# A change to a kernel

A Trainium2 kernel in raw Bass. Each change is traced through the code before it is run; then its result is given, and at the end why.

## The inputs

The reference program's inputs, by name, type and shape:

~~~text
x: float32 [8, 100, 512]
ctx_1024: float32 [8, 722, 512]
mask_BxS2_bk0: bool [8, 722]
L0_ffn_gate: float32 [512, 16]
L0_ffn_W1: float32 [16, 512, 1024]
L0_ffn_b1: float32 [16, 1024]
L0_ffn_W2: float32 [16, 1024, 512]
L0_ffn_b2: float32 [16, 512]
L1_xattn_ln_x_g: float32 [512]
L1_xattn_ln_x_b: float32 [512]
L1_xattn_ln_l_g: float32 [512]
L1_xattn_ln_l_b: float32 [512]
L1_xattn_q_gamma: float32 [64]
L1_xattn_k_gamma: float32 [64]
L1_xattn_W_q: float32 [512, 512]
L1_xattn_W_kv: float32 [512, 1024]
L1_xattn_W_out: float32 [512, 512]
L1_xattn_b_out: float32 [512]
L1_ffn_Wg: float32 [4, 512]
L1_ffn_bg: float32 [4]
L1_ffn_Wi: float32 [2048, 512]
L1_ffn_Wo: float32 [512, 2048]
L1_ffn_A: float32 [4, 4, 512]
L1_ffn_B: float32 [4, 2048, 4]
~~~

## The kernel

This version passes the check below. Parts that the changes do not touch are left out, as marked.

~~~python
import numpy as np
import concourse.bass as bass
from concourse import mybir
from contextlib import ExitStack
FP32 = mybir.dt.float32
BF16 = mybir.dt.bfloat16
I32 = mybir.dt.int32
U32 = mybir.dt.uint32
ALU = mybir.AluOpType
ACT = mybir.ActivationFunctionType
AX = mybir.AxisListType.X
B, S, D = 8, 100, 512
C = 722
P = 128
# ... lines 15 to 17 left out
NB = P // B
BL = -(-C // NB)
SK = 2
ST = S + SK * (NB - 1)
BIG = 1e30
EPS = 1e-5
def allocator(nc, ctx):
# ... lines 25 to 29 left out
    def sb(name, shape, dt=FP32):
        return ctx.enter_context(nc.sbuf_tensor(name, shape, dt))
    def pb(name, shape):
# ... lines 33 to 35 left out
        bank = ctx.enter_context(nc.psum_tensor(name, [P, 512], FP32))[0:shape[0], 0:n]
# ... lines 37 to 41 left out
def make_linker(eng, sem):
    def link(ins):
        sem[1] += 1
        ins.then_inc(sem[0], 1)
        eng.wait_ge(sem[0], sem[1])
    return link
def distances(nc, io, res):
    ctx = ExitStack()
    with ctx:
        sb, pb, sem = allocator(nc, ctx)
# ... lines 52 to 55 left out
        mv = sb("mv_a", [S, B, 2])
# ... lines 57 to 68 left out
        x_in, rows_in, id0, id1, on = sem("x_in"), [sem(f"rows_in{b}") for b in range(B)], sem("id0"), sem("id1"), sem("ones_set")
# ... lines 70 to 106 left out
        def _(dve):
# ... lines 108 to 114 left out
            for b in range(B):
                ins = dve.bn_aggr(mv[:, b, :], stats[:, b, :])
            link(ins)
            dve.tensor_scalar(rstd[:, :], mv[:, :, 1], EPS, None, ALU.add).then_inc(var_ok, 1)
            dve.wait_ge(st_ok, 1)
            link(dve.reciprocal(rstd[:, :], rstd[:, :]))
            for b in range(B):
                dve.tensor_scalar(xl[:, b, :], x_sb[:, b, :], mv[:, b, 0:1], rstd[:, b:b + 1],
                                  ALU.subtract, ALU.mult).then_inc(xl_ok, 1)
            for b in range(B):
                dve.wait_ge(tp_ok, b + 1)
                dve.tensor_scalar(xlT[:, :, b * S:(b + 1) * S], tp[b % 2][:, :, 0:S], -2.0, None, ALU.mult).then_inc(xt_ok, 1)
# ... lines 127 to 133 left out
                    dve.wait_ge(ds_ok, b - 1)
                for t in range(CT):
                    if t % TPT == 0:
                        dve.wait_ge(pd_ok, 2 * b + t // TPT + 1)
                    r, q = CR[t], t % TPT
                    ins = dve.scalar_tensor_tensor(d2[0:r, b % 2, t, :], pd[t // TPT][0:r, q * S:(q + 1) * S],
                                                   aa[0:r, b * CT + t:b * CT + t + 1], bb[0:r, b * S:(b + 1) * S],
                                                   ALU.add, ALU.add)
                    if q == TPT - 1:
                        ins.then_inc(d2_ok, 1)
                dve.wait_ge(d2_ok, 2 * b + 2)
                dve.tensor_scalar(d2[:, b % 2, :, :], d2[:, b % 2, :, :], 0.0, None, ALU.max).then_inc(rs_ok, 1)
        def roots(act, b):
            act.wait_ge(rs_ok, b + 1)
            if b >= 2:
                act.wait_ge(ds_out[b % 2], 32 * (b // 2))
            act.activation(ds[:, b % 2, :, :], d2[:, b % 2, :, :], ACT.Sqrt).then_inc(ds_ok, 1)
        @block.scalar
        def _(act):
            act.wait_ge(var_ok, 1)
            act.activation(rstd[:, :], rstd[:, :], ACT.Sqrt).then_inc(st_ok, 1)
            n = 0
            for g in range(2):
                act.wait_ge(xt_ok, 4 * g + 4)
                act.activation(xlq[:, :, g * 400:(g + 1) * 400], xlT[:, :, g * 400:(g + 1) * 400], ACT.Square,
                               scale=0.5).then_inc(xq_ok, 1)
            act.wait_ge(res["z0"], 1)
            for b in range(B):
                act.wait_ge(rows_in[b], 32)
                for t in range(CT):
                    if n:
                        act.wait_ge(aa_ok, n)
                    r = CR[t]
                    act.activation(sqj[0:r, :], ctx_rows[0:r, b * CT + t, :], ACT.Square,
                                   accum_out=aa[0:r, b * CT + t:b * CT + t + 1]).then_inc(aa_ok, 1)
                    n += 1
                if b >= 1:
                    roots(act, b - 1)
            roots(act, B - 1)
        @block.tensor
        def _(pe):
            pe.wait_ge(id1, 1)
            pe.wait_ge(on, 1)
            for b in range(B):
                pe.wait_ge(xl_ok, b + 1)
                if b >= 2:
                    pe.wait_ge(xt_ok, b - 1)
                for k in range(KD):
                    ins = pe.transpose(tp[b % 2][:, k, 0:S], xl[:, b, k * P:(k + 1) * P], ident[0:S, 0:S])
                ins.then_inc(tp_ok, 1)
            for g in range(2):
                pe.wait_ge(xq_ok, g + 1)
                for k in range(KD):
                    ins = pe.matmul(pbb[g][:, 0:400], ones[:, :], xlq[:, k, g * 400:(g + 1) * 400], start=k == 0, stop=k == KD - 1)
                ins.then_inc(bb_mm, 1)
            for b in range(B):
                pe.wait_ge(ct_in[b % 2], 16 * (b // 2 + 1))
                for t in range(CT):
                    r, q = CR[t], t % TPT
                    if q == 0 and b >= 1:
                        pe.wait_ge(d2_ok, 2 * b + t // TPT - 1)
                    for k in range(KD):
                        ins = pe.matmul(pd[t // TPT][0:r, q * S:(q + 1) * S], cT[b % 2][:, k, t * P:t * P + r],
                                        xlT[:, k, b * S:(b + 1) * S], start=k == 0, stop=k == KD - 1)
                    if q == TPT - 1:
                        ins.then_inc(pd_ok, 1)
def warp(nc, io, res):
    ctx = ExitStack()
    with ctx:
        sb, pb, sem = allocator(nc, ctx)
        cost_mem = sb("cost_mem", [P, (BL + 2) * ST])
        cost = cost_mem[:, 0:BL * ST].rearrange("p (a s) -> p a s", s=ST)
        path = cost_mem[:, 0:(BL + 2) * ST // 2].bitcast(BF16).rearrange("p (a s) -> p a s", s=ST)
        rise = cost_mem[:, (BL + 2) * ST // 2:(BL + 2) * ST].bitcast(BF16).rearrange("p (a s) -> p a s", s=ST)
        reach_mem = sb("reach_mem", [P, (BL + 2) * ST])
        reach = reach_mem[:, 0:(BL + 1) * (ST + 1)].rearrange("p (a s) -> p a s", s=ST + 1)
        reach_up = sb("reach_up", [P, BL + 1, ST + 1])
        path_down = reach_up[:, :, :].rearrange("p a s -> p (a s)")[:, 0:BL * ST // 2 + 1].bitcast(BF16)[:, 0:BL * ST].rearrange("p (a s) -> p a s", s=ST)
        step_min = sb("step_min", [P, BL])
        topcol = sb("topcol", [P, 1])
# ... lines 214 to 223 stand in the diff
        scanned, handed, scanned_r, handed_r = sem("scanned"), sem("handed"), sem("scanned_r"), sem("handed_r")
        topped, least, flowed, summed = sem("topped"), sem("least"), sem("flowed"), sem("summed")
        p_out, zero_set, z_out = sem("p_out"), sem("zero_set"), sem("z_out")
        turned, row_out = sem("turned"), sem("row_out")
        zero = sb("zero", [P, D])
# ... lines 229 to 245 stand in the diff
                             res["dist"][:, k * BL:k * BL + r, :]).then_inc(c_in, 16)
            sp.wait_ge(zero_set, 1)
            for t in range(SLOT_TILES):
                sp.dma_start(res["xg"][t * P:(t + 1) * P, :], zero[:, :]).then_inc(z_out, 16)
                sp.dma_start(res["yg"][t * P:(t + 1) * P, :], zero[:, :]).then_inc(z_out, 16)
            sp.wait_ge(row_out, BL)
            for k in range(NB):
                r = BL if k < NB - 1 else last_rows
                sp.dma_start(res["path"][:, k * BL:k * BL + r, :],
                             path_down[k * B:(k + 1) * B, 0:r, SK * k:SK * k + S]).then_inc(p_out, 16)
            sp.wait_ge(p_out, 16 * NB)
# ... lines 257 to 262 stand in the diff
            pool.memset(down[:, :], 0.0).then_inc(k_set, 1)
            pool.memset(up[:, :], 0.0).then_inc(k_set, 1)
            pool.memset(lastrow[:, :], 0.0).then_inc(k_set, 1)
            pool.wait_ge(k_set, 6)
            pool.affine_select(out=lastrow[:, :], in_=lastrow[:, :], compare_op=ALU.is_gt, fill=1.0, base=P - B,
                               pattern=[[0, 1]], channel_multiplier=-1).then_inc(k2_set, 1)
            pool.memset(reach[0:B, 0, 0:1], 0.0).then_inc(k2_set, 1)
            pool.memset(topcol[0:B, :], BIG).then_inc(k2_set, 1)
            pool.affine_select(out=down[:, :], in_=down[:, :], compare_op=ALU.not_equal, fill=1.0, base=B,
# ... lines 272 to 290 stand in the diff
            def hand(s, u):
                pe.wait_ge(scanned, s + 1)
                pe.matmul(ph[u][:, 0:1], down[:, :], reach[:, BL, s + 1:s + 2], start=True, stop=True).then_inc(handed, 1)
            for s in range(ST - SK):
                hand(s, s % U)
            def hand_back(n, s, u):
                pe.wait_ge(scanned_r, n + 1)
                pe.matmul(ph[u][:, 0:1], up[:, :], path[:, BL + 1, s:s + 1], start=True, stop=True).then_inc(handed_r, 1)
            for n in range(ST - SK):
                hand_back(n, ST - 1 - n, n % U)
# ... lines 301 to 360 stand in the diff
SLOT_TILES = B * S * TOPK // P + E_N
XT = B * S
def layernorm_stats(link, dve, src, stats, mv, n):
    for i in range(n):
        ins = dve.bn_stats(stats[:, i, :], src[:, i, :])
    link(ins)
    for i in range(n):
        ins = dve.bn_aggr(mv[:, i, :], stats[:, i, :])
    link(ins)
def route(nc, io, res):
    ctx = ExitStack()
    with ctx:
        sb, pb, sem = allocator(nc, ctx)
        x_sb, ctx_rows, ident, ones = res["x"], res["ctx_rows"], res["ident"], res["ones"]
        pathb = sb("pathb", [P, B * CT, S], BF16)
        pathf = sb("pathf", [P, B * CT, S])
        gate_w = sb("gate_w", [P, KD, E_N])
        xn = sb("xn", [S, B, D])
        stats, mv, rstd = sb("stats_c", [S, B, 6]), sb("mv_c", [S, B, 2]), sb("rstd_c", [S, B])
        xnT = [sb(f"xnT{i}", [P, KD, S]) for i in range(2)]
        logit = sb("logit", [S, B, E_N])
        prob = sb("prob", [S, B, E_N])
        lmax, lsum = sb("lmax", [S, B]), sb("lsum", [S, B])
        top = sb("top", [S, B, 8])
        topi = sb("topi", [S, B, 8], U32)
        topf = sb("topf", [S, B, 8])
        tsum = sb("tsum", [S, B])
        iota_e = sb("iota_e", [S, E_N])
        hot = [sb(f"hot{k}", [S, B, E_N]) for k in range(TOPK)]
        chosen = sb("chosen", [S, B, E_N])
        before = sb("before", [S, S])
        tot = sb("tot", [S, B, E_N])
        off = sb("off", [S, B + 1, E_N])
        ntile, tiles_to, one_e = sb("ntile", [S, E_N]), sb("tiles_to", [S, E_N]), sb("one_e", [S, E_N])
        slot = sb("slot", [S, B, E_N])
        picked = sb("picked", [S, B, E_N])
        slotf = sb("slotf", [S, TOPK, B])
        px = [pb(f"px{i}", [S, D]) for i in range(2)]
        pt = [pb(f"pt{i}", [P, KD, P]) for i in range(2)]
        pl = pb("pl", [S, B, E_N])
        prank = pb("prank", [S, B * E_N])
        ptot = pb("ptot", [S, B, E_N])
        path_in, gate_in = sem("path_in"), sem("gate_in")
        pathf_ok, px_ok, x_ok, var_ok, st_ok, xn_ok = (sem(n) for n in ("pathf_ok", "px_ok", "x_ok", "var_c", "st_c", "xn_ok"))
        pt_ok, xnT_ok, pl_ok, sub_ok, exp_ok, cs_ok = (sem(n) for n in ("pt_ok", "xnT_ok", "pl_ok", "sub_ok", "exp_ok", "cs_ok"))
        cs0, hot_ok, rank_ok, slot_ok, sent = (sem(n) for n in ("cs0", "hot_ok", "rank_ok", "slot_ok", "sent"))
        block = ctx.enter_context(nc.Block())
        @block.sync
        def _(sp):
            sp.dma_start(gate_w[:, :, :], io["gate"].rearrange("(k p) e -> p k e", p=P)).then_inc(gate_in, 16)
            for b in range(B):
                sp.dma_start(pathb[:, b * CT:b * CT + CT - 1, :],
                             res["path"][b, 0:P * (CT - 1), :].rearrange("(t p) j -> p t j", p=P)).then_inc(path_in, 16)
                sp.dma_start(pathb[0:CR[-1], b * CT + CT - 1, :], res["path"][b, P * (CT - 1):C, :]).then_inc(path_in, 16)
        @block.gpsimd
        def _(pool):
            pool.iota(iota_e[:, :], pattern=[[1, E_N]], base=0, channel_multiplier=0,
                      allow_small_or_imprecise_dtypes=True).then_inc(cs_ok, 1)
            pool.memset(before[:, :], 1.0).then_inc(cs0, 1)
            pool.wait_ge(cs0, 1)
            pool.affine_select(out=before[:, :], in_=before[:, :], compare_op=ALU.is_gt, fill=0.0, base=0,
                               pattern=[[1, S]], channel_multiplier=-1).then_inc(cs_ok, 1)
            pool.wait_ge(slot_ok, 1)
            for k in range(TOPK):
                for b in range(B):
                    pool.indirect_dma_start(out=res["xg"], out_offset=bass.IndirectOffsetOnAxis(ap=res["slots"][:, k * B + b:k * B + b + 1], axis=0),
                                            in_=xn[:, b, :], in_offset=None).then_inc(sent, 16)
            pool.wait_ge(sent, 16 * TOPK * B)
        @block.tensor
        def _(pe):
            for b in range(B):
                pe.wait_ge(pathf_ok, b + 1)
                if b >= 2:
                    pe.wait_ge(x_ok, b - 1)
                for t in range(CT):
                    r = CR[t]
                    ins = pe.matmul(px[b % 2][:, :], pathf[0:r, b * CT + t, :], ctx_rows[0:r, b * CT + t, :], start=t == 0, stop=t == CT - 1)
                ins.then_inc(px_ok, 1)
            pe.wait_ge(gate_in, 16)
            for b in range(B):
# ... lines 441 to 461 left out
        def _(dve):
# ... lines 463 to 473 left out
            layernorm_stats(link, dve, x_sb, stats, mv, B)
            dve.tensor_scalar(rstd[:, :], mv[:, :, 1], EPS, None, ALU.add).then_inc(var_ok, 1)
            dve.wait_ge(st_ok, 1)
            link(dve.reciprocal(rstd[:, :], rstd[:, :]))
            for b in range(B):
                dve.tensor_scalar(xn[:, b, :], x_sb[:, b, :], mv[:, b, 0:1], rstd[:, b:b + 1], ALU.subtract, ALU.mult).then_inc(xn_ok, 1)
# ... lines 480 to 486 left out
            dve.tensor_tensor(logit[:, :, :], pl[:, :, :], lmax[:, :].unsqueeze(2).broadcast_to([S, B, E_N]), ALU.subtract).then_inc(sub_ok, 1)
# ... lines 488 to 490 left out
            link(dve.tensor_tensor(prob[:, :, :], prob[:, :, :], lsum[:, :].unsqueeze(2).broadcast_to([S, B, E_N]), ALU.mult))
# ... lines 492 to 499 left out
            for k in range(TOPK):
                ins = dve.tensor_tensor(hot[k][:, :, :], iota_e[:, :].unsqueeze(1).broadcast_to([S, B, E_N]),
                                        topf[:, :, k:k + 1].broadcast_to([S, B, E_N]), ALU.is_equal)
# ... lines 503 to 509 left out
            for k in range(TOPK):
                dve.tensor_tensor(res["gates"][:, k, :], top[:, :, k], tsum[:, :], ALU.mult)
# ... lines 512 to 517 left out
            for m in range(1, -(-XT // P)):
                link(dve.scalar_tensor_tensor(ntile[:, :], off[:, B, :], float(P * m), ntile[:, :], ALU.is_gt, ALU.add))
            link(dve.tensor_tensor_scan(tiles_to[:, :], one_e[:, :], ntile[:, :], 0.0, ALU.mult, ALU.add))
            dve.memset(res["table"][:, 0:1], 0)
            dve.tensor_copy(res["table"][:, 1:E_N + 1], tiles_to[:, :])
            link(dve.tensor_tensor(ntile[:, :], tiles_to[:, :], ntile[:, :], ALU.subtract))
            link(dve.tensor_tensor(slot[:, :, :], prank[:, :].rearrange("p (b e) -> p b e", e=E_N), off[:, 0:B, :], ALU.add))
            link(dve.scalar_tensor_tensor(slot[:, :, :], ntile[:, :].unsqueeze(1).broadcast_to([S, B, E_N]), float(P), slot[:, :, :], ALU.mult, ALU.add))
            for k in range(TOPK):
                link(dve.tensor_tensor(picked[:, :, :], hot[k][:, :, :], slot[:, :, :], ALU.mult))
                link(dve.tensor_reduce(slotf[:, k, :], picked[:, :, :], AX, ALU.add))
            dve.tensor_copy(res["slots"][:, :], slotf[:, :, :].rearrange("p k b -> p (k b)")).then_inc(slot_ok, 1)
INNER, HEADS, DH = 512, 8, 64
# ... lines 531 to 533 left out
def keep_rows(io, res, sb, sem, banks):
# ... lines 535 to 548 left out
    stats, mv, rstd = sb("stats_k", [P, B, 6]), sb("mv_k", [P, B, 2]), sb("rstd_k", [P, B])
# ... lines 550 to 563 left out
    def constants(pool):
# ... lines 565 to 576 left out
        pool.affine_select(out=lower[:, :], in_=lower[:, :], compare_op=ALU.is_gt, fill=0.0, base=0,
# ... lines 578 to 600 left out
    def read_index(dve, b):
# ... lines 602 to 604 left out
        dve.tensor_scalar(kbias[:, b, 0:KC], pfil[b % 2][0:S, :], -BIG, BIG, ALU.mult, ALU.add).then_inc(idx_rd, 1)
    def rows(dve, link):
# ... lines 607 to 618 left out
        link(dve.scalar_tensor_tensor(pos[:, :, :], pos[:, :, :], 1.0, kept[:, :, :], ALU.add, ALU.mult))
        link(dve.tensor_scalar(pos[:, :, :], pos[:, :, :], -1.0, None, ALU.add))
        link(dve.tensor_scalar(flag[:, :], off[:, CT, :], float(KC), None, ALU.is_gt))
        link(dve.tensor_tensor_scan(runs[:, :], one8[:, :], flag[:, :], 0.0, ALU.mult, ALU.add))
# ... lines 623 to 625 left out
        for b in range(B):
            if b >= 2:
                dve.wait_ge(idx_mm, b - 1)
            for t in range(CT):
                ins = dve.tensor_scalar(sel[b % 2][:, t, :], slots_row[:, :], pos[:, t, b:b + 1], None, ALU.is_equal)
# ... lines 631 to 635 left out
        link(dve.scalar_tensor_tensor(idxf[:, :], t128[:, :], float(P), idxf[:, :], ALU.mult, ALU.add))
# ... lines 637 to 640 left out
        layernorm_stats(link, dve, rk, stats, mv, B)
        dve.tensor_scalar(rstd[:, :], mv[:, :, 1], EPS, None, ALU.add).then_inc(vark, 1)
        dve.wait_ge(sqk, 1)
        link(dve.reciprocal(rstd[:, :], rstd[:, :]))
        for b in range(B):
            dve.tensor_scalar(rk[:, b, :], rk[:, b, :], mv[:, b, 0:1], rstd[:, b:b + 1], ALU.subtract, ALU.mult)
    def free(act):
        act.wait_ge(idx_rd, B)
    return load, constants, gather, ranks, choose, root, rows, free
def experts(nc, io, res):
    ctx = ExitStack()
    with ctx:
        sb, pb, sem = allocator(nc, ctx)
# ... lines 654 to 667 left out
        ph = [bank[:, 0:P] for bank in banks]
        py = pb("py", [P, D])
# ... lines 670 to 681 left out
        def tiles_of(eng, e):
            a = eng.value_load(first_tile[0:1, bass.ds(e, 1)], min_val=0, max_val=SLOT_TILES - 1)
            b = eng.value_load(first_tile[0:1, bass.ds(e + 1, 1)], min_val=1, max_val=SLOT_TILES)
            return a, b
        @block.sync
        def _(sp):
            def load(e, u):
                sp.dma_start(W1[u][:, :, :], io["W1"][bass.ds(e, 1), :, :].rearrange("o (k p) h -> p (o k) h", p=P)).then_inc(w_in[u], 16)
                sp.dma_start(W2[u][:, :, :], io["W2"][bass.ds(e, 1), :, :].rearrange("o (j p) d -> p (o j) d", p=P)).then_inc(w_in[u], 16)
                sp.dma_start(b2[u][:, :], io["b2"][bass.ds(e, 1), :].broadcast_to([P, D])).then_inc(w_in[u], 16)
# ... lines 692 to 714 left out
        def _(pe):
# ... lines 716 to 735 left out
            with pe.Fori(0, E_N - 1, 2) as e:
                for u in range(2):
                    t0, t1 = tiles_of(pe, e + u)
                    with pe.Fori(t0, t1) as w:
                        pe.wait_ge(w_in[u], 24 * e + 48)
                        pe.wait_ge(xt_ok, w + 1)
                        for j in range(HJ + 2):
                            if j < HJ:
                                pe.wait_ge(relu_ok, 8 * w + j + 1)
                                for k in range(KD):
                                    ins = pe.matmul(ph[j % NH][:, :], W1[u][:, k, j * P:(j + 1) * P],
# ... lines 747 to 755 left out
        def _(act):
            def keep(w, u):
                act.wait_ge(xt_mm, w + 1)
                act.copy(xgT[:, bass.ds(w, 1), :].rearrange("p o t -> p (o t)"), ptx[u][:, :]).then_inc(xt_ok, 1)
# ... lines 760 to 766 left out
            with act.Fori(0, E_N - 1, 2) as e:
                for u in range(2):
                    t0, t1 = tiles_of(act, e + u)
                    with act.Fori(t0, t1) as w:
                        for j in range(HJ):
                            act.wait_ge(h_mm, 8 * w + j + 1)
                            act.activation(hT[:, j, :], ph[j % NH][:, :], ACT.Relu,
                                           bias=b1[:, bass.ds((e + u) * HJ + j, 1)]).then_inc(relu_ok, 1)
        @block.vector
        def _(dve):
# ... lines 777 to 786 left out
            for i in range(TOPK * B):
# ... lines 788 to 791 left out
                dve.scalar_tensor_tensor(x_sb[:, b, :], yk[0:S, i % NY, :], res["gates"][:, k, b:b + 1], x_sb[:, b, :],
                                         ALU.mult, ALU.add).then_inc(added, 1)
# ... lines 794 to 810 left out
def attend(nc, io, res):
    ctx = ExitStack()
    with ctx:
        sb, pb, sem = allocator(nc, ctx)
        x_sb, ident, rows, lat = res["x"], res["ident"], res["rows_k"], res["lat"]
        Wq, Wkv, Wo = res["Wq"], res["Wkv"], res["Wo"]
        vec, qk_scale, bout = res["vec"], res["qk_scale"], res["bout"]
        stats, mv, rstd = sb("stats_e", [S, B, 6]), sb("mv_e", [S, B, 2]), sb("rstd_e", [S, B])
# ... lines 819 to 833 left out
        least = [sb(f"least{u}", [S, HEADS]) for u in range(2)]
# ... lines 835 to 951 left out
        def _(sp):
            sp.dma_start(vec[:, :, :], io["vec"]).then_inc(res["vec_in"], 16)
            sp.dma_start(gammas[:, :], io["gammas"]).then_inc(res["vec_in"], 16)
            sp.dma_start(bout[:, :], io["bout"].rearrange("(o d) -> o d", o=1).broadcast_to([S, D])).then_inc(res["vec_in"], 16)
# ... lines 956 to 959 left out
        def _(pool):
            def stage(n, u):
# ... lines 962 to 964 left out
                pool.tensor_copy(st_g[:, :], rows[:, bass.ds(n, 1), :].rearrange("p o d -> p (o d)"))
                pool.tensor_copy(st_l[:, :], lat[:, bass.ds(n, 1), :].rearrange("p o d -> p (o d)"))
                pool.tensor_copy(kb[u][:, :], res["kbias"][:, bass.ds(n, 1), :].rearrange("p o d -> p (o d)")).then_inc(staged, 1)
            def norms(n):
                for i in range(3):
# ... lines 970 to 973 left out
                    pool.tensor_tensor(sq[0:r, :], qkn[0:r, i, :], qkn[0:r, i, :], ALU.mult).then_inc(sq_ok, 1)
# ... lines 975 to 988 left out
        def _(act):
            def soft(b, u, h):
                act.wait_ge(least_ok, 8 * b + h + 3)
                act.wait_ge(p_mm, 8 * b + h + 1)
                act.activation(pr[h % 2][:, :], sc[h % 2][:, :], ACT.Exp, bias=least[u][:, h:h + 1], scale=-1.0,
# ... lines 994 to 1055 left out
        def _(dve):
            link = make_linker(dve, res["dve_chain"])
            def reduce(n, i):
# ... lines 1059 to 1062 left out
                dve.tensor_scalar(ssq[0:r, i, :], ssq[0:r, i, :], 1.0 / DH, 1e-16, ALU.mult, ALU.max).then_inc(ss_ok, 1)
            def unit(n, i):
# ... lines 1065 to 1067 left out
                dve.tensor_tensor(q, q, rn[0:r, i, :].unsqueeze(2).broadcast_to([r, HEADS, DH]), ALU.mult).then_inc(unit_ok, 1)
            def prepare(n, u, i):
                if i == 0:
                    dve.wait_ge(t_mm, 6 * n + 1)
                    for k in range(KD):
                        ins = dve.tensor_scalar(lnT[:, k, 0:KC], bt[:, k * P:(k + 1) * P], vec[:, 0, k:k + 1], vec[:, 1, k:k + 1],
                                                ALU.mult, ALU.add)
# ... lines 1075 to 1090 left out
            def lowest(b, u, h):
# ... lines 1092 to 1094 left out
                dve.tensor_tensor_reduce(out=sc[h % 2][:, :], in0=bs[h % 2][:, :], in1=kb[u][:, :], scale=1.0, scalar=3e38,
                                         op0=ALU.add, op1=ALU.min, accum_out=least[u][:, h:h + 1]).then_inc(least_ok, 1)
# ... lines 1097 to 1101 left out
            def sums_over(b, u):
# ... lines 1103 to 1107 left out
                dve.tensor_tensor(o[:, :].rearrange("p (h d) -> p h d", d=DH), bo[:, :].rearrange("p (h d) -> p h d", d=DH),
                                  rtot[:, :].unsqueeze(2).broadcast_to([S, HEADS, DH]), ALU.mult).then_inc(o_ok, 1)
# ... lines 1110 to 1130 left out
            for i in range(2):
                src = x_sb if i == 0 else lat
                layernorm_stats(link, dve, src, stats, mv, B)
                dve.tensor_scalar(rstd[:, :], mv[:, :, 1], EPS, None, ALU.add).then_inc(var_ok, 1)
                dve.wait_ge(root_ok, i + 1)
                link(dve.reciprocal(rstd[:, :], rstd[:, :]))
                for b in range(B):
                    ins = dve.tensor_scalar(lat[:, b, :], src[:, b, :], mv[:, b, 0:1], rstd[:, b:b + 1], ALU.subtract, ALU.mult)
# ... lines 1139 to 1141 left out
            dve.scalar_tensor_tensor(qk_scale[:, :], gammas[:, 0:1], -DH ** -0.5, gammas[:, 1:2], ALU.mult, ALU.mult).then_inc(res["vec_ok"], 1)
# ... lines 1143 to 1155 left out
def attend_full(nc, io, res):
    NT = CT + 1
# ... lines 1158 to 1162 left out
    with ctx:
        sb, pb, sem = allocator(nc, ctx)
# ... lines 1165 to 1167 left out
        stats, mv, rstd = sb("stats_d", [P, CT, 6]), sb("mv_d", [P, CT, 2]), sb("rstd_d", [P, CT])
        rows = sb("rows_d", [P, NT, D])
# ... lines 1170 to 1178 left out
        low, least, total, rtot = sb("low_d", [S, 2]), sb("least_d", [S, 1]), sb("total_d", [S, HEADS]), sb("rtot_d", [S, HEADS])
# ... lines 1180 to 1186 left out
        def each_full(eng, body):
            with eng.Fori(0, B) as b:
                f = eng.value_load(res["flag"][0:1, bass.ds(b, 1)], min_val=0, max_val=1)
                r = eng.value_load(res["runs"][0:1, bass.ds(b, 1)], min_val=0, max_val=B - 1)
                with eng.If(f == 1):
                    body(b, r)
        @block.sync
        def _(sp):
            def body(b, r):
                sp.wait_ge(batch_done, r + 1)
                sp.dma_start(rows[:, 0:CT - 1, :], io["ctx"][bass.ds(b, 1), 0:P * (CT - 1), :].rearrange("o (t p) d -> p (o t) d", p=P)).then_inc(d_in, 16)
                sp.dma_start(rows[0:CR[-1], CT - 1, :], io["ctx"][bass.ds(b, 1), P * (CT - 1):C, :].rearrange("o p d -> (o p) d")).then_inc(d_in, 16)
                sp.dma_start(mask8[:, :], io["mask"][bass.ds(b, 1), :].broadcast_to([S, C])).then_inc(d_in, 16)
            each_full(sp, body)
        @block.tensor
        def _(pe):
            def body(b, r):
# ... lines 1204 to 1220 left out
                for t in range(NT):
                    turn(turned(bt, rows[0:KR[t], t, :], KR[t]))
# ... lines 1223 to 1226 left out
                for t in range(NT):
                    turn(turned(bt, rows[0:KR[t], t, :], KR[t]))
# ... lines 1229 to 1251 left out
        def _(act):
            def body(b, r):
                act.wait_ge(ask_act, (HEADS + 1) * r + 1)
                act.activation(rstd[:, :], rstd[:, :], ACT.Sqrt).then_inc(act_did, 1)
                for h in range(HEADS):
                    act.wait_ge(ask_act, (HEADS + 1) * r + h + 2)
                    act.activation(pr[:, :], sc[:, :], ACT.Exp, bias=least[:, 0:1], scale=-1.0, accum_out=total[:, h:h + 1]).then_inc(act_did, 1)
# ... lines 1259 to 1270 left out
        def _(dve):
            dve.memset(rows[:, CT - 1, :], 0.0)
# ... lines 1273 to 1275 left out
            def body(b, r):
# ... lines 1277 to 1289 left out
                for t in range(CT):
                    dve.bn_stats(stats[0:CR[t], t, :], rows[0:CR[t], t, :])
                dve.drain()
                for t in range(CT):
                    dve.bn_aggr(mv[0:CR[t], t, :], stats[0:CR[t], t, :])
                dve.drain()
                for t in range(CT):
                    dve.tensor_scalar(rstd[0:CR[t], t:t + 1], mv[0:CR[t], t, 1:2], EPS, None, ALU.add)
# ... lines 1298 to 1300 left out
                for t in range(CT):
                    dve.tensor_scalar(rows[0:CR[t], t, :], rows[0:CR[t], t, :], mv[0:CR[t], t, 0:1], rstd[0:CR[t], t:t + 1], ALU.subtract, ALU.mult)
                dve.tensor_copy(rows[0:S, CT, :], lat[:, bass.ds(b, 1), :].rearrange("p o d -> p (o d)"))
                dve.tensor_copy(bias[:, 0:C], mask8[:, :])
                dve.drain()
                dve.tensor_scalar(bias[:, 0:C], bias[:, 0:C], -BIG, BIG, ALU.mult, ALU.add)
                dve.memset(bias[:, C:NKD], 0.0)
                give()
                for t in range(NT):
                    take()
                    i = 0 if t < CT else 2
                    for k in range(KD):
                        dve.tensor_scalar(lnT[:, k, cols[t]:cols[t] + KR[t]], bt[:, k * P:k * P + KR[t]], vec[:, i, k:k + 1],
                                          vec[:, i + 1, k:k + 1], ALU.mult, ALU.add)
                    give()
                def unit(x, rr):
                    xh = x.rearrange("p (h d) -> p h d", d=DH)
                    dve.tensor_tensor(sc[0:S, 0:D] if rr == S else prT[0:rr, 0:6, :].rearrange("p t s -> p (t s)")[:, 0:D], x, x, ALU.mult)
# ... lines 1319 to 1322 left out
                    dve.tensor_scalar(ssq[0:rr, :], ssq[0:rr, :], 1.0 / DH, 1e-16, ALU.mult, ALU.max)
                    ask(None, ask_pool, pool_did, NT + 1, g)
                    dve.tensor_tensor(xh, xh, rn[0:rr, :].unsqueeze(2).broadcast_to([rr, HEADS, DH]), ALU.mult)
                for t in range(NT):
                    take()
                    dve.tensor_copy(rows[0:KR[t], t, :], b0[0:KR[t], :])
                    dve.drain()
                    unit(rows[0:KR[t], t, :], KR[t])
# ... lines 1331 to 1344 left out
                dve.tensor_scalar(qT[:, :, :], bt[:, :].rearrange("p (k s) -> p k s", k=KD)[:, :, 0:S], qk_scale[:, 0:1], None, ALU.mult)
                give()
                for h in range(HEADS):
# ... lines 1348 to 1352 left out
                    dve.tensor_tensor(least[:, :], low[:, 0:1], low[:, 1:2], ALU.min)
# ... lines 1354 to 1365 left out
                dve.tensor_tensor(o[:, :].rearrange("p (h d) -> p h d", d=DH), bo[0:S, :].rearrange("p (h d) -> p h d", d=DH),
                                  rtot[:, :].unsqueeze(2).broadcast_to([S, HEADS, DH]), ALU.mult)
# ... lines 1368 to 1381 left out
def feed_forward(nc, io, res):
    ctx = ExitStack()
    with ctx:
        sb, pb, sem = allocator(nc, ctx)
# ... lines 1386 to 1390 left out
        stats, mv, rstd = sb("stats_f", [S, B, 6]), sb("mv_f", [S, B, 2]), sb("rstd_f", [S, B])
# ... lines 1392 to 1418 left out
        def _(sp):
            sp.dma_start(WgA[:, :, :], io["WgA"].rearrange("(k p) e -> p k e", p=P)).then_inc(w_in, 16)
            sp.dma_start(bg[:, :], io["bg"].rearrange("(o e) -> o e", o=1).broadcast_to([S, E_L])).then_inc(w_in, 16)
# ... lines 1422 to 1506 left out
        def _(dve):
            link = make_linker(dve, res["dve_chain"])
            layernorm_stats(link, dve, x_sb, stats, mv, B)
            dve.tensor_scalar(rstd[:, :], mv[:, :, 1], EPS, None, ALU.add).then_inc(var_ok, 1)
            dve.wait_ge(root_ok, 1)
            link(dve.reciprocal(rstd[:, :], rstd[:, :]))
            for b in range(B):
                dve.tensor_scalar(xn[:, b, :], x_sb[:, b, :], mv[:, b, 0:1], rstd[:, b:b + 1], ALU.subtract, ALU.mult).then_inc(xn_ok, 1)
# ... lines 1515 to 1522 left out
            link(dve.tensor_tensor(sc4, lga[:, :, 0:E_L], bg[:, :].unsqueeze(1).broadcast_to([S, B, E_L]), ALU.add))
            link(dve.tensor_reduce(lmax[:, :], sc4, AX, ALU.max))
            dve.tensor_tensor(sc4, sc4, lmax[:, :].unsqueeze(2).broadcast_to([S, B, E_L]), ALU.subtract).then_inc(sub_ok, 1)
# ... lines 1526 to 1528 left out
            link(dve.tensor_tensor(sc4, sc4, lsum[:, :].unsqueeze(2).broadcast_to([S, B, E_L]), ALU.mult))
# ... lines 1530 to 1536 left out
            for k in range(2):
                ins = dve.tensor_tensor(hot[k][:, :, :], iota_e[:, :].unsqueeze(1).broadcast_to([S, B, E_L]),
                                        topf[:, :, k:k + 1].broadcast_to([S, B, E_L]), ALU.is_equal)
            link(ins)
            link(dve.tensor_tensor(hot[1][:, :, :], hot[1][:, :, :], hot[0][:, :, :], ALU.subtract))
            for b in range(B):
                for k in range(2):
                    ins = dve.tensor_tensor(low[:, b, 32 * k:32 * k + ER].rearrange("p (e r) -> p e r", r=R_L),
                                            lga[:, b, E_L:E_L + ER].rearrange("p (e r) -> p e r", r=R_L),
                                            hot[k][:, b, :].unsqueeze(2).broadcast_to([S, E_L, R_L]), ALU.mult)
# ... lines 1547 to 1550 left out
            for i in range(2 * B):
# ... lines 1552 to 1554 left out
                dve.tensor_scalar(wrep[i % 2][:, :], ones[0:S, :], top[:, b, k:k + 1], None, ALU.mult).then_inc(rep_ok, 1)
# ... lines 1556 to 1560 left out
            def weigh(i, k):
# ... lines 1562 to 1565 left out
                dve.scalar_tensor_tensor((h1, h2)[k][i % 2][:, :], bank[i % NBK][:, 0:NT4], 0.0, wb[k][:, g * NT4:(g + 1) * NT4],
                                         ALU.max, ALU.mult).then_inc((read1, read2)[k], 1)
# ... lines 1568 to 1580 left out
def build(nc, io, scratch):
    ctx = ExitStack()
    with ctx:
        sb, pb, sem = allocator(nc, ctx)
# ... lines 1585 to 1595 left out
        with ExitStack() as rows:
            res["ctx_rows"] = rows.enter_context(nc.sbuf_tensor("ctx_rows", [P, B * CT, D], FP32))
# ... lines 1598 to 1612 left out
def kernel(**inputs):
# ... lines 1614 to 1638 left out
    sc = {"dist": nc.dram_tensor("dist", (8, 722, 100), FP32, kind="Internal").ap(),
          "xg": nc.dram_tensor("xg", (SLOT_TILES * P, D), FP32, kind="Internal").ap(),
          "yg": nc.dram_tensor("yg", (SLOT_TILES * P, D), FP32, kind="Internal").ap(),
          "path": nc.dram_tensor("path", (8, 722, 100), BF16, kind="Internal").ap()}
# ... lines 1643 to 1645 left out
~~~

## The check

Each version is built for the chip and then run in the instruction-level simulator with its race detector on. The run must end, and the outputs must be finite and agree with the reference within bounds. A version can fail by a data race, a semaphore race, a deadlock, NaN or inf, wrong values, a read of memory that it has not written, or a refusal by the build. The simulator fills memory that was never written with NaN and refuses most reads of bytes that still belong to an earlier tile.

## Change 1, to the kernel above

~~~diff
--- before.py
+++ after.py
@@ -214,10 +214,11 @@
         lastrow = sb("lastrow", [P, 1])
         down = sb("down", [P, P])
         up = sb("up", [P, P], BF16)
-        move = reach_mem[:, :].bitcast(BF16).rearrange("p (m a s) -> p m a s", m=2, s=ST)
-        CH = ST // 5
+        move = reach_mem[:, 0:(BL + 2) * ST // 2].bitcast(BF16).rearrange("p (a s) -> p a s", s=ST)
+        CH = ST // 2
         best = sb("best", [P, BL, CH])
-        flow = sb("flow", [P, 2, BL + 2], BF16)
+        diag = sb("diag", [P, BL, CH], BF16)
+        flow = sb("flow", [P, BL + 2], BF16)
         into = sb("into", [P, BL + 1], BF16)
         ph = [pb(f"ph{i}", [P, 512]) for i in range(4)]
         c_in, c_set, k_set, k2_set = sem("c_in"), sem("c_set"), sem("k_set"), sem("k2_set")
@@ -229,17 +230,26 @@
         last_rows = C - (NB - 1) * BL
         U = len(ph)
         block = ctx.enter_context(nc.Block())
-        def turn_rows(eng, copy, k):
+        def turn_rows(eng, copy, rows):
             eng.wait_ge(scanned, ST)
-            for a in range(k, BL + 1, 3):
+            for a in rows:
                 copy(reach_up[:, BL - a, :], reach[:, a, :]).then_inc(turned, 1)
-        def rows_out(eng, copy, k):
+        def moves(dve, c, link):
+            cd, cu, cl = reach_up[:, 1:BL + 1, c:c + CH], reach_up[:, 1:BL + 1, c + 1:c + CH + 1], reach_up[:, 0:BL, c:c + CH]
+            mv, rs = move[:, 1:BL + 1, c:c + CH], rise[:, 1:BL + 1, c:c + CH]
+            dve.tensor_tensor(mv, cl, cu, ALU.is_lt)
+            link(dve.tensor_tensor(best[:, :, :], cu, cl, ALU.min))
+            link(dve.tensor_tensor(diag[:, :, :], cd, best[:, :, :], ALU.is_le))
+            link(dve.tensor_tensor(mv, mv, diag[:, :, :], ALU.is_gt))
+            link(dve.tensor_tensor(mv, mv, diag[:, :, :], ALU.subtract))
+            link(dve.tensor_scalar(rs, mv, 0.0, None, ALU.is_equal))
+        def rows_out(eng, copy, rows):
             eng.wait_ge(scanned_r, ST)
-            for a in range(k, BL, 3):
+            for a in rows:
                 copy(path_down[:, a, :], path[:, BL - a, :]).then_inc(row_out, 1)
         @block.sync
         def _(sp):
-            sp.wait_ge(c_set, 1)
+            sp.wait_ge(c_set, 2)
             for k in range(NB):
                 r = BL if k < NB - 1 else last_rows
                 sp.dma_start(cost[k * B:(k + 1) * B, 0:r, SK * k:SK * k + S],
@@ -257,6 +267,7 @@
             sp.wait_ge(z_out, 32 * SLOT_TILES)
         @block.gpsimd
         def _(pool):
+            pool.memset(cost[P - 32:P, last_rows:BL, ST - S:S], BIG).then_inc(c_set, 1)
             pool.memset(reach[:, 0, 0:SK + 1], BIG).then_inc(k_set, 1)
             pool.memset(reach[:, 1:BL + 1, 0], BIG).then_inc(k_set, 1)
             pool.memset(topcol[:, :], 0.0).then_inc(k_set, 1)
@@ -272,19 +283,17 @@
                                pattern=[[-1, P]], channel_multiplier=1).then_inc(k2_set, 1)
             pool.affine_select(out=up[:, :], in_=up[:, :], compare_op=ALU.not_equal, fill=1.0, base=-B,
                                pattern=[[-1, P]], channel_multiplier=1).then_inc(k2_set, 1)
-            turn_rows(pool, pool.tensor_copy, 1)
-            rows_out(pool, pool.tensor_copy, 1)
+            turn_rows(pool, pool.tensor_copy, range(1, BL + 1, 8))
+            rows_out(pool, pool.tensor_copy, range(1, BL, 8))
         @block.scalar
         def _(act):
             for s in range(SK, ST):
                 act.wait_ge(handed, s - SK + 1)
                 act.activation(reach[:, 0, s + 1:s + 2], ph[(s - SK) % U][:, 0:1], ACT.Identity, bias=topcol[:, 0:1]).then_inc(topped, 1)
-            turn_rows(act, act.copy, 2)
-            rows_out(act, act.copy, 2)
-        def col(a, d):
-            return a.rearrange("p a o -> p (a o)") if d == 2 else a.rearrange("p m a o -> p m (a o)")
-        def col2(a):
-            return a.rearrange("p a o -> p o a").broadcast_to([P, 2, BL + 2])
+            turn_rows(act, act.copy, [a for a in range(0, BL + 1, 3) if a % 8 != 1])
+            rows_out(act, act.copy, [a for a in range(0, BL, 3) if a % 8 != 1])
+        def col(a):
+            return a.rearrange("p a o -> p (a o)")
         @block.tensor
         def _(pe):
             pe.wait_ge(k2_set, 5)
@@ -301,60 +310,55 @@
         @block.vector
         def _(dve):
             link = make_linker(dve, res["dve_chain"])
-            dve.memset(cost[:, :, :], BIG).then_inc(c_set, 1)
+            dve.memset(cost[:, :, 0:ST - S], BIG)
+            dve.memset(cost[:, :, S:ST], BIG).then_inc(c_set, 1)
             dve.memset(zero[:, :], 0.0).then_inc(zero_set, 1)
             dve.wait_ge(k2_set, 5)
             dve.wait_ge(c_in, 16 * NB)
             def step(s, u):
                 if s:
                     dve.wait_ge(scanned, s)
-                dve.tensor_tensor(step_min[:, :], col(reach[:, 1:BL + 1, s:s + 1], 2),
-                                  col(reach[:, 0:BL, s:s + 1], 2), ALU.min).then_inc(least, 1)
+                dve.tensor_tensor(step_min[:, :], col(reach[:, 1:BL + 1, s:s + 1]),
+                                  col(reach[:, 0:BL, s:s + 1]), ALU.min).then_inc(least, 1)
                 if u is not None:
                     dve.wait_ge(topped, s - SK + 1)
                 dve.wait_ge(least, s + 1)
-                dve.tensor_tensor_scan(col(reach[:, 1:BL + 1, s + 1:s + 2], 2), step_min[:, :],
-                                       col(cost[:, :, s:s + 1], 2), reach[:, 0, s + 1:s + 2],
+                dve.tensor_tensor_scan(col(reach[:, 1:BL + 1, s + 1:s + 2]), step_min[:, :],
+                                       col(cost[:, :, s:s + 1]), reach[:, 0, s + 1:s + 2],
                                        ALU.min, ALU.add).then_inc(scanned, 1)
             for s in range(SK):
                 step(s, None)
             for s in range(SK, ST):
                 step(s, (s - SK) % U)
-            turn_rows(dve, dve.tensor_copy, 0)
+            turn_rows(dve, dve.tensor_copy, [a for a in range(BL + 1) if a % 3 and a % 8 != 1])
             dve.memset(path[:, 0, :], 0.0)
             dve.memset(rise[:, 0, :], 1.0)
             dve.memset(rise[:, BL + 1, :], 0.0)
             dve.wait_ge(turned, BL + 1)
-            dve.memset(move[:, :, 0, :], 0.0)
-            link(dve.memset(move[:, :, BL + 1, :], 0.0))
+            dve.memset(move[:, 0, :], 0.0)
+            link(dve.memset(move[:, BL + 1, :], 0.0))
             for c in range(0, ST, CH):
-                cd, cu, cl = reach_up[:, 1:BL + 1, c:c + CH], reach_up[:, 1:BL + 1, c + 1:c + CH + 1], reach_up[:, 0:BL, c:c + CH]
-                lf, dg, rs = move[:, 0, 1:BL + 1, c:c + CH], move[:, 1, 1:BL + 1, c:c + CH], rise[:, 1:BL + 1, c:c + CH]
-                link(dve.tensor_tensor(best[:, :, :], cu, cl, ALU.min))
-                link(dve.tensor_tensor(lf, cl, cu, ALU.is_lt))
-                link(dve.tensor_tensor(dg, cd, best[:, :, :], ALU.is_le))
-                link(dve.scalar_tensor_tensor(lf, dg, 0.5, lf, ALU.is_lt, ALU.mult))
-                link(dve.tensor_tensor(rs, dg, lf, ALU.is_equal))
+                moves(dve, c, link)
             seed = dve.memset(into[:, :], 0.0)
             link(seed)
             link(dve.tensor_copy(into[:, BL - last_rows:BL - last_rows + 1], lastrow[:, 0:1]))
             def back(n, s, u):
                 if n:
                     dve.wait_ge(scanned_r, n)
-                    dve.tensor_tensor(flow[:, :, :], col(move[:, :, :, s + 1:s + 2], 3),
-                                      col2(path[:, :, s + 1:s + 2]), ALU.mult).then_inc(flowed, 1)
+                    dve.tensor_tensor(flow[:, :], col(move[:, :, s + 1:s + 2]), col(path[:, :, s + 1:s + 2]),
+                                      ALU.mult).then_inc(flowed, 1)
                     dve.wait_ge(flowed, n)
-                    dve.tensor_tensor(into[:, :], flow[:, 0, 1:BL + 2], flow[:, 1, 0:BL + 1], ALU.add).then_inc(summed, 1)
+                    dve.tensor_tensor(into[:, :], flow[:, 1:BL + 2], flow[:, 0:BL + 1], ALU.subtract).then_inc(summed, 1)
                     dve.wait_ge(summed, n)
                 if u is not None:
                     dve.wait_ge(handed_r, n - SK + 1)
-                dve.tensor_tensor_scan(col(path[:, 1:BL + 2, s:s + 1], 2), col(rise[:, 0:BL + 1, s:s + 1], 2), into[:, :],
-                                       0.0 if u is None else ph[u][:, 0:1], ALU.mult, ALU.add).then_inc(scanned_r, 1)
+                dve.tensor_tensor_scan(col(path[:, 1:BL + 2, s:s + 1]), col(rise[:, 0:BL + 1, s:s + 1]), into[:, :],
+                                       0.0 if u is None else ph[u][:, 0:1], ALU.mult, ALU.max).then_inc(scanned_r, 1)
             for n in range(SK):
                 back(n, ST - 1 - n, None)
             for n in range(SK, ST):
                 back(n, ST - 1 - n, (n - SK) % U)
-            rows_out(dve, dve.tensor_copy, 0)
+            rows_out(dve, dve.tensor_copy, [a for a in range(BL) if a % 3 and a % 8 != 1])
 E_N, H = 16, 1024
 HJ = H // P
 TOPK = 3
~~~

### Trace

1. The hunks in order.
- `move` becomes one BF16 plane `[P, BL+2, ST]` on the first half of `reach_mem`; `CH = ST // 2`; `best` grows; new `diag`; `flow` loses a plane.
- `turn_rows` and `rows_out` take row lists (`turned`, `row_out`); new helper `moves` touches `move`, `rise`, `best`, `diag`; the sync wait becomes `c_set >= 2`.
- GpSimd gains a `memset` of `cost[P - 32:P, last_rows:BL, ST - S:S]`, incrementing `c_set`.
- GpSimd and ScalarE get new row lists; `col` is simplified.
- VectorE: the `cost` memset splits in two, row lists change, `moves` replaces the loop body, `back` uses one plane, `subtract` and `max`.

2. Numbers. NB = 16, BL = ceil(722/16) = 46, ST = 100 + 2·15 = 130, `last_rows` = 722 − 690 = 32, CH = 65, so c = 0, 65. `move` covers 48·130/2 = 3120 fp32 words = 6240 BF16 = 48 × 130. The largest `reach_up` column read is c + CH + 1 = 131 = ST + 1 as a slice end, in bounds. Space: `best` goes from 46·26·4 = 4784 to 11960 bytes and `diag` adds 5980, about 13 KiB more. The total cannot be formed, as the resident tensors of `build` are left out.

3. Is every byte of `cost` written before the scans? VectorE writes columns 0:30 and 100:130, all rows and partitions. Block k's DMA writes partitions 8k:8k+8, columns 2k:2k+100. For k = 0 that is 0:100, for k = 7 14:114, for k = 15 30:130. Columns 30:100 are thus covered for k < 15 in all 46 rows. For k = 15 only rows 0:32 arrive; rows 32:46 of columns 30:100 come from the GpSimd memset on partitions 96:128, which contain 120:128 and start on a quadrant boundary. Coverage is complete.

4. Are those writes ordered? The GpSimd region (columns 30:100) is disjoint from both VectorE regions. It overlaps the DMAs of k = 12 to 14, which come after `sp.wait_ge(c_set, 2)`. `c_set` has exactly two increments, so 2 is met only when both have fired. The first VectorE memset, `dve.memset(cost[:, :, 0:ST - S], BIG)`, has no increment of its own; the DMA of k = 0 overwrites its columns. The Trainium skill (PSUM — Partial Sum Buffer) states that the VectorE queue is strict FIFO and that an engine-attached increment fires at completion. The increment on the following memset is taken to cover it; the page states queue order, not completion order, so some doubt stays. The scans read after `dve.wait_ge(c_in, 16 * NB)`, which follows all three memsets through the sync engine.

5. Row lists of `turn_rows`, a in 0..46. GpSimd takes 1, 9, 17, 25, 33, 41 (6). ScalarE takes the 16 multiples of 3 from 0 to 45 without 9 and 33 (14). VectorE takes the 31 non-multiples without 1, 17, 25, 41 (27). The sum is 47 = BL + 1, each row once, matching `dve.wait_ge(turned, BL + 1)`. For `rows_out`, a in 0..45: 6 + 14 + (30 − 4) = 46, matching `sp.wait_ge(row_out, BL)`. Both waits are for the full count, so the three incrementing engines cannot meet them ambiguously.

6. Aliases. `move` overwrites `reach`. The copies out of `reach` end before the `turned` wait, which precedes `dve.memset(move[:, 0, :], 0.0)`. The last TensorE read of `reach` leads through `handed`, `topped` to the last scan. `path_down` overwrites `reach_up`; each copier waits `scanned_r >= ST`, after the linked `moves` reads.

7. `moves`, trip c = 0. The first instruction, `dve.tensor_tensor(mv, cl, cu, ALU.is_lt)`, has no link. It reads `reach_up`, behind the `turned` wait, and writes rows 1:47 of `move`, after the linked memset of row 47. Its neighbour writes `best` and does not read `mv`. `mv` is first read by the `is_gt` instruction, with two linked instructions between. The Trainium skill (VectorE: DVE Perf Modes) warns that a same-engine read-after-write without a semaphore reads stale data, and says a semaphore or one intervening instruction removes this. Both are present here. `best` is written, linked, then read; `diag` likewise. On trip c = 65 the `is_lt` writes columns 65:130, after the linked `is_equal` of trip 0, and the rewrite of `best` and `diag` follows linked readers. All operands are SBUF on partitions 0:128, so both inputs start in the same quadrant.

8. Values of `move`. With l = (cl < cu) and d = (cd <= best): `is_gt` gives 1 only for l = 1, d = 0, the old `lf`. The subtraction gives +1 for left, −1 for diagonal, 0 for neither. `rs` = (mv == 0) is 1 when neither holds, as the old `dg == lf` was, since both were never 1 together. All values are exact in BF16.

9. `back`. `flow[a]` = move·path, and `into[i]` = flow[i+1] − flow[i]. The old value was L[i+1] + D[i]. With path in {0, 1}:
- row i+1 left: +1, row i+1 diagonal: −1;
- row i diagonal: +1, row i left: −1.

A single spurious −1 meets `max` against rise·state >= 0 and vanishes. Can +1 and −1 cancel? That needs rows i and i+1 both on the path in column s+1. Two path cells stacked in one column are joined by a rise: the one met first in scan order, row i, has move 0. So flow[i] = 0 whenever both are on the path, and `into[i]` is +1 exactly when the old one was.

10. Boundary rows and `max` against `add`. `path[:, 0, :]` is 0 with `move` row 0 zero; row 47 has `move` zero, so a handed-on cell adds nothing to `flow`. `rise[:, 0, :]` = 1 passes the PSUM initial value to row 1. A single path enters a cell from one source only, so old sums never exceeded 1 and `max` equals `add`. At n = 0 `into` is the seed: 1 at index 14 on partitions 120:128, giving path row 15, which is `path_down` row 31, the last real row. The state before it is 0, so the BIG rows 32:46 stay off the path. At n = 1 and n = 129 the waits `scanned_r >= n`, `flowed >= n`, `summed >= n` stand as before, with one increment per trip. `move` columns 1..129 and all 48 rows are written before the first read, and `flow` is fully written before the subtraction.

11. Legality. The scan takes op pair (`mult`, `max`) with one PSUM scalar; which pairs a scan admits the Trainium skill does not say. GpSimd touches SBUF only.

12. Weighing. Counts agree, `cost` is fully initialised, and the signed encoding reproduces the old path. The riskiest new access is the k = 0 DMA over the uncounted first `cost` memset, closed by `sp.wait_ge(c_set, 2)` through the next memset's increment. Next is the unlinked `is_lt`, closed by `link(dve.tensor_tensor(best[:, :, :], cu, cl, ALU.min))`. Space remains unsummed. The version is expected to pass, with a data race as the likeliest alternative.

Verdict before the run: it passes the check (chance of passing: 77 in 100).

### Result

The version failed with a data race.

~~~text
RaceCondition: Serialization hazard (Pool instruction with Q7 core 0 writing SBUF partitions 96-111 then Pool instruction with Q7 core 6 writing SBUF partitions 96-111): the earlier instruction is Pool instruction #9 and engine Pool is only synchronized with Pool instructions through #8 when the current instruction issues; two Q7 cores both reading, or both writing, the same 16 SBUF partitions at the same time can corrupt data and hang the Pool engine (seen on trn2 hardware). Make the Pool engine wait for the earlier instruction's completion before it issues the current one.
Earlier instruction:
I-814 :  PL Memset out=[dt.float32@cost_mem_set+603230:[[6240, 32], [130, 14], [1, 70]]] mode=Const constant=1900671690  update:S[c_set]++1
Current instruction:
I-815 :  PL Memset out=[dt.float32@reach_mem_set:[[6240, 128], [1, 3]]] mode=Const constant=1900671690  update:S[k_set]++1
~~~

## Trying a fix

Both numbers in the message belong to Pool. The earlier instruction, #9, is `pool.memset(cost[P - 32:P, last_rows:BL, ST - S:S], BIG)`: offset 603230 = 96·6240 + 32·130 + 30. Cores are counted from the operand's start partition, so core 0 serves 96-111 and core 1 serves 112-127. The next instruction, `pool.memset(reach[:, 0, 0:SK + 1], BIG)`, starts at partition 0, so core 6 serves 96-111. No wait separates them, and different bytes do not help. The added memset set this off. A repair can hold Pool until that memset completes. `c_set` receives two increments, so only 2 proves Pool's. A wait directly after it covers every later Pool instruction. The two printed memsets on `0:B` keep core 0 on its own partitions.

~~~diff
--- before.py
+++ after.py
@@ -269,4 +269,5 @@
         def _(pool):
             pool.memset(cost[P - 32:P, last_rows:BL, ST - S:S], BIG).then_inc(c_set, 1)
+            pool.wait_ge(c_set, 2)
             pool.memset(reach[:, 0, 0:SK + 1], BIG).then_inc(k_set, 1)
             pool.memset(reach[:, 1:BL + 1, 0], BIG).then_inc(k_set, 1)
~~~

A count of 2 on `c_set` requires Pool's increment, so memset #9 is complete before core 6 starts on 96-111. VectorE's counted memset comes before any printed wait of its block, so no cycle of waits arises, and no count or space changes. The remaining risk is a fault hidden so far: the unsummed space was settled by the build, while the new scan operators and the signed `move` values have not yet been compared. These looked sound in the trace. Chance of passing: 88 in 100.

The patched version passed the check.

The run confirms that the patched version ends without a race and with outputs within bounds; it was not run on a chip. The patch cures the fault, but orders more than needed: a count of 2 also waits for VectorE's `dve.memset(cost[:, :, S:ST], BIG)`, which the Pool memsets do not need. A wait on a semaphore of Pool's own would wait for Pool's memset alone.

## Why change 1 failed

The deciding rule comes from the message: two Q7 cores must not both write the same 16 partitions at once, even in different tensors. Before the change, every GpSimd operand of `warp` started at partition 0, `topcol[0:B, :]` included. As cores are counted from the operand's start partition, each group of 16 partitions kept one core, and back-to-back Pool writes needed no wait for this hazard.

The message reports possible corruption and hangs, seen on trn2 hardware.

The trace in hindsight. No step looked at the GpSimd instruction after the new memset. Step 3 cleared it with "partitions 96:128, which contain 120:128 and start on a quadrant boundary", a point about coverage. Step 4 tested it only against VectorE and the DMAs: "The GpSimd region (columns 30:100) is disjoint from both VectorE regions." Step 11 closed the engine with "GpSimd touches SBUF only."

None of the three asked which core serves which partitions. The printed code showed the only GpSimd operand of `warp` not starting at partition 0, followed by six full-height memsets before `pool.wait_ge(k_set, 6)`. The Trainium skill (GPSIMD Engine Reference) warns that consecutive Pool instructions are no barrier between Q7 cores. Its example is a stale read, but that was reason to raise the question.

The counts of steps 2, 5 and 10 recount correctly. Step 12 named the wrong access as the riskiest: the k = 0 DMA over the uncounted first `cost` memset stands in the patched version too, and the checker accepts it there.

To carry over. When a change adds a GpSimd compute instruction or moves the start partition of its operand, count the Q7 cores from that start partition, and do the same for the GpSimd instructions around it. Where two different cores would both write, or both read, the same 16 partitions, in any tensor, Pool must wait for the earlier instruction's completion before it issues the later one.
